# A change to a kernel

A Trainium2 kernel in Tile. Each change is traced through the code before it is run; then its result is given, and at the end why.

## The inputs

From the reference program:

~~~python
kernel_name = 'mk_adj_preln_d2_adj_256_8f8e17'
def setup_inputs(seed: int = 0):
    np.random.seed(seed)
    _w = jnp.asarray
    def _rec_inputs():
        import jax
        import jax.numpy as jnp
        _gk = jax.random.key(seed)
        x = -0.0005207 + 1.001 * jax.random.normal(jax.random.fold_in(_gk, 1), (8, 2048, 256), jnp.float32)
        _w = (1.0 + jnp.arange(2048, dtype=jnp.float32)) ** -0.5
        _w = _w / _w.mean()
        _pij = jnp.clip(0.0078125 * _w[:, None] * _w[None, :], 0.0, 1.0)
        _a = jax.random.uniform(jax.random.fold_in(_gk, 2), (2048, 2048)) < _pij
        adj = _a.astype(jnp.int32)
        return x, adj
    x, adj = _rec_inputs()
    def _L0_gnn_setup():
        import jax, jax.numpy as jnp
        import numpy as np
        import math
        CHUNK = 256
        NUM_HEADS = 4
        EPS = 1e-05
        key = jax.random.key(seed)
        ks = jax.random.split(key, 12)
        B, N, F = (4, 2048, 256)
        x = jax.random.normal(ks[0], (B, N, F), dtype=jnp.float32)
        adj_matrix = jax.random.randint(ks[1], (N, N), 0, 2, dtype=jnp.int32)
        s = 1.0 / math.sqrt(F)
        Wq = jax.random.normal(ks[2], (F, F), dtype=jnp.float32) * s
        bq = jnp.zeros((F,), dtype=jnp.float32)
        Wk = jax.random.normal(ks[3], (F, F), dtype=jnp.float32) * s
        bk = jnp.zeros((F,), dtype=jnp.float32)
        Wv = jax.random.normal(ks[4], (F, F), dtype=jnp.float32) * s
        bv = jnp.zeros((F,), dtype=jnp.float32)
        Wo = jax.random.normal(ks[5], (F, F), dtype=jnp.float32) * s
        bo = jnp.zeros((F,), dtype=jnp.float32)
        gamma = jnp.ones((F,), dtype=jnp.float32)
        beta = jnp.zeros((F,), dtype=jnp.float32)
        return {'x': x, 'adj_matrix': adj_matrix, 'Wq': Wq, 'bq': bq, 'Wk': Wk, 'bk': bk, 'Wv': Wv, 'bv': bv, 'Wo': Wo, 'bo': bo, 'gamma': gamma, 'beta': beta}
    _L0_gnn_all = _L0_gnn_setup()
    _L0_gnn_in = {k: v for k, v in _L0_gnn_all.items() if k in ('Wq', 'bq', 'Wk', 'bk', 'Wv', 'bv', 'Wo', 'bo', 'gamma', 'beta', )}
    del _L0_gnn_all
    def _L1_gnn_setup():
        import jax, jax.numpy as jnp
        import numpy as np
        IN_F = 256
        OUT_F = 256
        ALPHA = 0.01
        NEG_INF = -1000000000.0
        key = jax.random.key(seed)
        k_inp, k_adj, k_W, k_a = jax.random.split(key, 4)
        inp = jax.random.normal(k_inp, (8, 2048, IN_F), dtype=jnp.float32)
        adj = jax.random.randint(k_adj, (2048, 2048), 0, 2, dtype=jnp.int32)
        gain = 1.414
        lim_W = gain * np.sqrt(6.0 / (IN_F + OUT_F))
        W = jax.random.uniform(k_W, (IN_F, OUT_F), minval=-lim_W, maxval=lim_W, dtype=jnp.float32)
        lim_a = gain * np.sqrt(6.0 / (2 * OUT_F + 1))
        a = jax.random.uniform(k_a, (2 * OUT_F, 1), minval=-lim_a, maxval=lim_a, dtype=jnp.float32)
        return {'inp': inp, 'adj': adj, 'W': W, 'a': a}
    _L1_gnn_all = _L1_gnn_setup()
    _L1_gnn_in = {k: v for k, v in _L1_gnn_all.items() if k in ('W', 'a', )}
    del _L1_gnn_all
    return {
        "x": x,
        "adj": adj,
        "L0_gnn_Wq": _L0_gnn_in["Wq"],
        "L0_gnn_bq": _L0_gnn_in["bq"],
        "L0_gnn_Wk": _L0_gnn_in["Wk"],
        "L0_gnn_bk": _L0_gnn_in["bk"],
        "L0_gnn_Wv": _L0_gnn_in["Wv"],
        "L0_gnn_bv": _L0_gnn_in["bv"],
        "L0_gnn_Wo": _L0_gnn_in["Wo"],
        "L0_gnn_bo": _L0_gnn_in["bo"],
        "L0_gnn_gamma": _L0_gnn_in["gamma"],
        "L0_gnn_beta": _L0_gnn_in["beta"],
        "L1_gnn_W": _L1_gnn_in["W"],
        "L1_gnn_a": _L1_gnn_in["a"],
    }
~~~

## The kernel

This version passes the check below.

~~~python
from contextlib import ExitStack
import concourse.bass as bass
import concourse.tile as tile
from concourse import mybir
from concourse.masks import make_identity
from concourse._compat import with_exitstack
F32 = mybir.dt.float32
BF16 = mybir.dt.bfloat16
I32 = mybir.dt.int32
I8 = mybir.dt.int8
AF = mybir.ActivationFunctionType
ALU = mybir.AluOpType
AX = mybir.AxisListType
PSUM = bass.MemoryType.PSUM
P = 128
EPS = 1e-5
HEADS = 4
CHUNK = 256
CLIP = 10.0
SLOPE = 0.01
SHIFT = 30.0
@with_exitstack
def gnn_two_layers(
    ctx: ExitStack,
    tc: tile.TileContext,
    x: bass.AP,
    adj: bass.AP,
    wq: bass.AP,
    bq: bass.AP,
    wk: bass.AP,
    bk: bass.AP,
    wv: bass.AP,
    bv: bass.AP,
    wo: bass.AP,
    bo: bass.AP,
    gamma: bass.AP,
    beta: bass.AP,
    w1: bass.AP,
    a1: bass.AP,
    out: bass.AP,
):
    nc = tc.nc
    B, N, F = x.shape
    FC = F // P
    DH = F // HEADS
    NP = HEADS // 2
    NT = N // P
    NB = 512
    TB = NB // P
    NNB = N // NB
    NCH = N // CHUNK
    KT = CHUNK // P
    SC = float(DH) ** 0.5
    assert F == 256 and DH == 64 and N % NB == 0 and KT == 2
    const = ctx.enter_context(tc.tile_pool(name="const", bufs=1))
    xpool = ctx.enter_context(tc.tile_pool(name="xpool", bufs=2))
    small = ctx.enter_context(tc.tile_pool(name="small", bufs=4))
    ps = ctx.enter_context(tc.tile_pool(name="ps", bufs=2, space=PSUM))
    def ps_s():
        return ps.tile([P, 2, 512], F32, tag="s", name="ps_s")
    def ps_m():
        return ps.tile([P, 512], F32, tag="m", name="ps_m", bufs=4)
    nc.scalar.preload_act_table_set("natural_log_exp_and_others")
    ident = const.tile([P, P], F32, name="ident")
    make_identity(nc, ident)
    ident_b = const.tile([P, P], BF16, name="ident_b")
    nc.vector.tensor_copy(ident_b, ident)
    neghalf = const.tile([P, TB], F32, name="neghalf")
    nc.gpsimd.memset(neghalf, -0.5)
    negshift = const.tile([P, 1], F32, name="negshift")
    nc.gpsimd.memset(negshift, -SHIFT)
    ones = const.tile([P, DH], F32, name="ones")
    nc.gpsimd.memset(ones, 1.0)
    def row_bcast(pool, src, name):
        t = pool.tile([P, F], F32, name=name)
        nc.sync.dma_start(t, bass.AP(tensor=src.tensor, offset=src.offset, ap=[[0, P], [1, F]]))
        return t
    def column(src, name):
        t = const.tile([P, FC], F32, name=name)
        nc.sync.dma_start(t, src.rearrange("(c p) -> p c", p=P))
        return t
    def load_x(b, nb, tag, bufs):
        t = xpool.tile([P, TB, F], F32, tag=tag, name=tag, bufs=bufs)
        nc.sync.dma_start(t, x[b, nb * NB:(nb + 1) * NB, :].rearrange("(t p) f -> p t f", p=P))
        return t
    bq_c = column(bq, "bq_c")
    bk_c = column(bk, "bk_c")
    bv_r = row_bcast(const, bv, "bv_r")
    wqT = const.tile([P, FC, F], F32, name="wqT")
    wkT = const.tile([P, FC, F], F32, name="wkT")
    wvT = const.tile([P, FC, F], F32, name="wvT")
    woT = const.tile([P, FC, F], F32, name="woT")
    w1s = const.tile([P, FC, F + 2], F32, name="w1s")
    bounds = [const.tile([P, NT, NB], I8, name=f"bound{nb}") for nb in range(NNB)]
    lone = const.tile([P, NT], F32, name="lone")
    g = const.tile([P, NT, F + 1], F32, name="g")
    nc.gpsimd.memset(g[:, :, F:F + 1], 1.0)
    with tc.tile_pool(name="setup", bufs=2) as setup:
        for w, wT in ((wq, wqT), (wk, wkT), (wv, wvT), (wo, woT)):
            raw = setup.tile([P, FC, F], F32, tag="raw", name="raw")
            nc.sync.dma_start(raw, w.rearrange("(c p) f -> p c f", p=P))
            pt = ps_m()
            for di in range(FC):
                for do in range(FC):
                    k = di * FC + do
                    nc.tensor.transpose(pt[:, k * P:(k + 1) * P], raw[:, do, di * P:(di + 1) * P], ident)
            nc.vector.tensor_copy(wT.rearrange("p c f -> p (c f)"), pt)
        for t in range(NT):
            rows = setup.tile([P, N], I32, tag="rows", name="rows", bufs=3)
            nc.sync.dma_start(rows, adj[t * P:(t + 1) * P, :])
            z = setup.tile([P, N], BF16, tag="z", name="z")
            nc.vector.tensor_scalar(z, rows, 0.0, None, op0=ALU.is_equal)
            junk = setup.tile([P, N], BF16, tag="junk", name="junk", bufs=1)
            nc.scalar.activation(junk, z, AF.Copy, accum_out=lone[:, t:t + 1])
            dst = bounds[t // TB]
            for half in range(NT // 8):
                pt = ps.tile([P, 8, P], BF16, tag="m", name="ps_z", bufs=4)
                for k in range(8):
                    m = half * 8 + k
                    nc.tensor.transpose(pt[:, k, :], z[:, m * P:(m + 1) * P], ident_b)
                nc.vector.tensor_scalar(
                    dst[:, half * 8:(half + 1) * 8, (t % TB) * P:(t % TB + 1) * P], pt,
                    -2.0 * CLIP * SC, CLIP * SC, op0=ALU.mult, op1=ALU.add,
                )
        nc.vector.tensor_scalar(lone, lone, float(N), None, op0=ALU.is_equal)
        nc.sync.dma_start(w1s[:, :, 0:F], w1.rearrange("(c p) f -> p c f", p=P))
        for i in range(2):
            a_r = row_bcast(setup, a1[i * F:(i + 1) * F, 0], f"a{i}_r")
            for c in range(FC):
                prod = setup.tile([P, F], F32, tag="prod", name="prod")
                nc.vector.scalar_tensor_tensor(
                    prod, w1s[:, c, 0:F], 1.0, a_r, op0=ALU.mult, op1=ALU.mult,
                    accum_out=w1s[:, c, F + i:F + i + 1],
                )
    work = ctx.enter_context(tc.tile_pool(name="work", bufs=2, reuse_waits="tile"))
    bo_r = row_bcast(const, bo, "bo_r")
    gamma_r = row_bcast(const, gamma, "gamma_r")
    beta_r = row_bcast(const, beta, "beta_r")
    def norm_stats(t4, mv, tiles):
        for t in tiles:
            stats = small.tile([P, 6], F32, tag="stats", name="stats")
            nc.vector.bn_stats(stats, t4[:, t, :])
            nc.vector.bn_aggr(mv[:, t, :], stats)
    def norm_power(mv, rn):
        ve = small.tile([P, TB], F32, tag="ve", name="ve")
        nc.vector.tensor_scalar_add(ve, mv[:, :, 1], EPS)
        nc.gpsimd.tensor_tensor(rn[:, 0, :], ve, neghalf, op=ALU.pow)
    def norm_shift(mv, rn):
        nc.vector.scalar_tensor_tensor(
            rn[:, 1, :], mv[:, :, 0], -1.0, rn[:, 0, :], op0=ALU.mult, op1=ALU.mult
        )
    def norm_tiles(tag, bufs):
        mv = small.tile([P, TB, 2], F32, tag="mv", name="mv")
        rn = small.tile([P, 2, TB], F32, tag=tag, name=tag, bufs=bufs)
        return mv, rn
    def normed(t4, rn, t2):
        hn = work.tile([P, 2, F], F32, tag="hn", name="hn", bufs=3)
        for i in range(2):
            t = 2 * t2 + i
            nc.scalar.activation(
                hn[:, i, :], t4[:, t, :], AF.Relu, bias=rn[:, 1, t:t + 1], scale=rn[:, 0, t:t + 1]
            )
        return hn
    def transposed(hns, c):
        pt = ps_m()
        for t in range(TB):
            nc.tensor.transpose(pt[:, t * P:(t + 1) * P], hns[t // 2][:, t % 2, c * P:(c + 1) * P], ident)
        return pt
    class Projection:
        def __init__(self, b):
            self.b = b
            self.q = self.k = self.v = None
            self.x, self.mv, self.rn, self.hns, self.hT = {}, {}, {}, {}, {}
        def load(self, nb):
            self.x[nb] = load_x(self.b, nb, "xp", 2)
            self.mv[nb], self.rn[nb] = norm_tiles("krn", 2 * NNB)
        def stats(self, nb, tiles):
            norm_stats(self.x[nb], self.mv[nb], tiles)
            if tiles[-1] == TB - 1:
                norm_power(self.mv[nb], self.rn[nb])
        def shift(self, nb):
            norm_shift(self.mv[nb], self.rn[nb])
        def norm(self, nb, t2):
            self.hns.setdefault(nb, []).append(normed(self.x[nb], self.rn[nb], t2))
        def turn(self, nb, c):
            if c == 0:
                self.hT[nb] = work.tile([P, FC, NB], F32, tag="hT", name="hT")
            pt = transposed(self.hns[nb], c)
            if c == 0:
                nc.vector.tensor_copy(self.hT[nb][:, 0, :], pt)
            else:
                nc.scalar.activation(self.hT[nb][:, 1, :], pt, AF.Copy)
        def tiles(self):
            self.q = [work.tile([P, N], F32, tag=f"q{i}", name=f"q{i}", bufs=1) for i in range(NP)]
            self.k = [work.tile([P, N], F32, tag=f"k{i}", name=f"k{i}", bufs=1) for i in range(NP)]
        def qk(self, nb):
            cols = slice(nb * NB, (nb + 1) * NB)
            for w, b_c, dst in ((wqT, bq_c, self.q), (wkT, bk_c, self.k)):
                for do in range(FC):
                    pp = ps_m()
                    for di in range(FC):
                        nc.tensor.matmul(
                            pp, w[:, di, do * P:(do + 1) * P], self.hT[nb][:, di, :],
                            start=di == 0, stop=di == FC - 1,
                        )
                    nc.scalar.activation(dst[do][:, cols], pp, AF.Identity, bias=b_c[:, do:do + 1])
        def values(self, nb):
            if self.v is None:
                self.v = work.tile([P, NT, F], F32, tag="v", name="v", bufs=1)
            for t2 in range(TB // 2):
                pp = ps_m()
                for i in range(2):
                    t = 2 * t2 + i
                    for di in range(FC):
                        nc.tensor.matmul(
                            pp[:, i * F:(i + 1) * F], self.hT[nb][:, di, t * P:(t + 1) * P], wvT[:, di, :],
                            start=di == 0, stop=di == FC - 1,
                        )
                t0 = nb * TB + 2 * t2
                nc.vector.tensor_tensor(
                    self.v[:, t0:t0 + 2, :], pp.rearrange("p (i f) -> p i f", i=2),
                    bv_r[:, None, :].to_broadcast([P, 2, F]), op=ALU.add,
                )
        def ready(self, nb):
            self.load(nb)
            self.stats(nb, range(TB))
            self.shift(nb)
            for t2 in range(TB // 2):
                self.norm(nb, t2)
            for c in range(FC):
                self.turn(nb, c)
    class Attention:
        STEPS = [(nb, p, j) for nb in range(NNB) for p in range(NP) for j in range(NCH)]
        def __init__(self, proj):
            self.q, self.k, self.v = proj.q, proj.k, proj.v
            self.es, self.both, self.num, self.rz, self.ctxT = {}, {}, {}, {}, {}
        def front(self, n):
            nb, p, j = self.STEPS[n]
            ss = []
            for kt in range(KT):
                mt = j * KT + kt
                s = ps_s()
                for i in range(2):
                    nc.tensor.matmul(
                        s[:, i, :], self.k[p][i * DH:(i + 1) * DH, mt * P:(mt + 1) * P],
                        self.q[p][i * DH:(i + 1) * DH, nb * NB:(nb + 1) * NB], start=True, stop=True,
                    )
                ss.append(s)
            es = self.es[n] = []
            for kt in range(KT):
                mt = j * KT + kt
                e = work.tile([P, 2, NB], F32, tag="e", name="e", bufs=6)
                nc.vector.scalar_tensor_tensor(
                    e, ss[kt], -CLIP * SC, bounds[nb][:, mt, :][:, None, :].to_broadcast([P, 2, NB]),
                    op0=ALU.max, op1=ALU.min,
                )
                nc.scalar.activation(e, e, AF.Exp, scale=1.0 / SC)
                es.append(e)
            both = self.both[n] = work.tile([P, 2, NB], F32, tag="both", name="both")
            nc.gpsimd.tensor_tensor(both, es[0], es[1], op=ALU.add)
        def back(self, n):
            nb, p, j = self.STEPS[n]
            es, both = self.es.pop(n), self.both.pop(n)
            num = self.num[n] = ps_m()
            for kt in range(KT):
                for i in range(2):
                    h = 2 * p + i
                    nc.tensor.matmul(
                        num[i * DH:(i + 1) * DH, :], self.v[:, j * KT + kt, h * DH:(h + 1) * DH],
                        es[kt][:, i, :], start=kt == 0, stop=kt == KT - 1,
                    )
            total = ps_m()
            for i in range(2):
                nc.tensor.matmul(total[i * DH:(i + 1) * DH, :], ones, both[:, i, :], start=True, stop=True)
            rz = self.rz[n] = work.tile([P, NB], F32, tag="rz", name="rz", bufs=3)
            nc.scalar.activation(rz, total, AF.Ln)
            nc.scalar.activation(rz, rz, AF.Exp, scale=-1.0)
        def close(self, n):
            nb, p, j = self.STEPS[n]
            num, rz = self.num.pop(n), self.rz.pop(n)
            if (p, j) == (0, 0):
                self.ctxT[nb] = work.tile([P, NP, NB], F32, tag="ctx", name="ctxT")
            dst = self.ctxT[nb][:, p, :]
            if j == 0:
                nc.vector.tensor_tensor(dst, num, rz, op=ALU.mult)
            else:
                nc.vector.tensor_tensor(rz, num, rz, op=ALU.mult)
                nc.gpsimd.tensor_tensor(dst, dst, rz, op=ALU.add)
    class Between:
        def __init__(self, nb, proj, attention, sd, sums):
            self.nb, self.proj, self.attention, self.sd, self.sums = nb, proj, attention, sd, sums
            self.hn0, self.pp, self.hns = {}, {}, []
        def load(self):
            self.x4 = load_x(self.proj.b, self.nb, "x", NNB)
        def residual(self, t2):
            self.hn0[t2] = normed(self.x4, self.proj.rn[self.nb], t2)
        def output(self, t2):
            ctxT = self.attention.ctxT[self.nb]
            pp = self.pp[t2] = ps_m()
            for i in range(2):
                t = 2 * t2 + i
                for c in range(FC):
                    nc.tensor.matmul(
                        pp[:, i * F:(i + 1) * F], ctxT[:, c, t * P:(t + 1) * P], woT[:, c, :],
                        start=c == 0, stop=c == FC - 1,
                    )
        def take(self, t2):
            if t2 == 0:
                self.o4 = work.tile([P, TB, F], F32, tag="o4", name="o4", bufs=1)
                self.mv, self.rn = norm_tiles("rn", 4)
            nc.vector.tensor_tensor(
                self.o4[:, 2 * t2:2 * t2 + 2, :], self.pp[t2].rearrange("p (i f) -> p i f", i=2),
                self.hn0[t2], op=ALU.add,
            )
        def bias(self):
            nc.vector.tensor_tensor(
                self.o4, self.o4, bo_r[:, None, :].to_broadcast([P, TB, F]), op=ALU.add
            )
        def stats(self, tiles):
            norm_stats(self.o4, self.mv, tiles)
            if tiles[-1] == TB - 1:
                norm_power(self.mv, self.rn)
        def scaled(self, t):
            o = self.o4[:, t, :]
            nc.vector.scalar_tensor_tensor(o, o, self.mv[:, t, 0:1], gamma_r, op0=ALU.subtract, op1=ALU.mult)
            nc.vector.scalar_tensor_tensor(o, o, self.rn[:, 0, t:t + 1], beta_r, op0=ALU.mult, op1=ALU.add)
        def add(self, t2):
            two = slice(2 * t2, 2 * t2 + 2)
            nc.gpsimd.tensor_tensor(self.x4[:, two, :], self.x4[:, two, :], self.o4[:, two, :], op=ALU.add)
        def stats1(self, tiles):
            if tiles[0] == 0:
                self.mv1, self.rn1 = norm_tiles("rn", 4)
            norm_stats(self.x4, self.mv1, tiles)
            if tiles[-1] == TB - 1:
                norm_power(self.mv1, self.rn1)
        def shift1(self):
            norm_shift(self.mv1, self.rn1)
        def norm1(self, t2):
            self.hns.append(normed(self.x4, self.rn1, t2))
        def turn1(self, c):
            self.pt = transposed(self.hns, c)
        def keep1(self, c):
            if c == 0:
                self.hT = work.tile([P, FC, NB], F32, tag="hT", name="hT")
            nc.scalar.activation(
                self.hT[:, c, :], self.pt, AF.Copy, accum_out=self.sums[:, self.nb, c:c + 1]
            )
        def values(self, t):
            pp = self.pp[t] = ps_m()
            for di in range(FC):
                nc.tensor.matmul(
                    pp[:, 0:F + 2], self.hT[:, di, t * P:(t + 1) * P], w1s[:, di, :],
                    start=di == 0, stop=di == FC - 1,
                )
        def keep(self, t):
            pp = self.pp[t]
            at = self.nb * TB + t
            nc.scalar.activation(g[:, at, 0:F], pp[:, 0:F], AF.Copy)
            nc.vector.tensor_copy(self.sd[:, :, at], pp[:, F:F + 2])
        def beside(self):
            return {
                0: [self.load],
                2: [lambda: self.residual(0), lambda: self.output(0)],
                3: [lambda: self.take(0), lambda: self.residual(1), lambda: self.output(1)],
                4: [lambda: self.take(1), self.bias],
                5: [lambda: self.stats(range(0, 2))],
                6: [lambda: self.stats(range(2, 4))],
                7: [lambda: self.scaled(0), lambda: self.scaled(1), lambda: self.add(0)],
                8: [lambda: self.scaled(2), lambda: self.scaled(3), lambda: self.add(1)],
                9: [lambda: self.stats1(range(0, 2))],
                10: [lambda: self.stats1(range(2, 4))],
                11: [self.shift1, lambda: self.norm1(0), lambda: self.norm1(1)],
                12: [lambda: self.turn1(0)],
                13: [lambda: self.keep1(0), lambda: self.turn1(1)],
                14: [lambda: self.keep1(1), lambda: self.values(0)],
                15: [lambda: self.keep(0), lambda: self.values(1)],
                16: [lambda: self.keep(1), lambda: self.values(2)],
                17: [lambda: self.keep(2), lambda: self.values(3)],
                18: [lambda: self.keep(3)],
            }
    class Layer1:
        def __init__(self, b, xs, sd, sums):
            self.b, self.xs, self.sd, self.sums = b, xs, sd, sums
            self.src = {}
        def mean(self):
            hsum = small.tile([P, FC], F32, tag="hsum", name="hsum")
            nc.vector.tensor_reduce(hsum, self.sums.rearrange("p n c -> p c n"), AX.X, ALU.add)
            pm = ps_m()[:, 0:F]
            for c in range(FC):
                nc.tensor.matmul(
                    pm, hsum[:, c:c + 1].to_broadcast([P, P]), w1s[:, c, 0:F], start=c == 0, stop=c == FC - 1
                )
            self.average = work.tile([P, F], F32, tag="mean", name="mean", bufs=1)
            nc.scalar.activation(self.average, pm, AF.Relu, scale=1.0 / N)
        def targets(self):
            self.cd = small.tile([P, 2, NT], F32, tag="cd", name="cd", bufs=2)
            nc.scalar.activation(self.cd[:, 0, :], self.sd[:, 1, :], AF.Exp)
            nc.scalar.activation(self.cd[:, 1, :], self.sd[:, 1, :], AF.Exp, scale=SLOPE, bias=negshift)
        def sources(self, nb):
            pt = ps_m() if nb < 2 or nb % 2 else ps_s()[:, 0, :]
            for i in range(TB):
                t = TB * nb + i
                nc.tensor.transpose(
                    pt[:, i * P:(i + 1) * P], self.sd[:, 0, t:t + 1].to_broadcast([P, P]), ident
                )
            self.src[nb] = work.tile([P, NB], F32, tag="src", name="src")
            nc.scalar.activation(self.src[nb], pt, AF.Exp, scale=1.0 - SLOPE, bias=negshift)
        def weights(self, nb, j2):
            w = work.tile([P, 2, NB], F32, tag="e", name="w", bufs=6)
            for i in range(2):
                j = 2 * j2 + i
                nc.vector.tensor_scalar(
                    w[:, i, :], self.src[nb], self.cd[:, 0, j:j + 1], self.cd[:, 1, j:j + 1],
                    op0=ALU.mult, op1=ALU.max,
                )
            nc.vector.scalar_tensor_tensor(
                w, bounds[nb][:, 2 * j2:2 * j2 + 2, :], 0.0, w, op0=ALU.is_gt, op1=ALU.mult
            )
            return w
        def accumulators(self, nb):
            if nb % 2 == 0:
                return [a[:, i, :] for a in (ps_s(), ps_s()) for i in range(2)]
            return [ps_m() for _ in range(TB)]
        def products(self, accs, w, j2):
            for i in range(2):
                j = 2 * j2 + i
                for t in range(TB):
                    nc.tensor.matmul(
                        accs[t][:, 0:F + 1], w[:, i, t * P:(t + 1) * P], g[:, j, :],
                        start=j == 0, stop=j == NT - 1,
                    )
        def finish(self, nb, accs):
            x4 = self.xs[nb]
            for t in range(TB):
                acc = accs[t]
                rz = small.tile([P, 1], F32, tag="rz1", name="rz1")
                nc.vector.tensor_scalar(rz, acc[:, F:F + 1], 1e-37, None, op0=ALU.max)
                nc.vector.reciprocal(rz, rz)
                r = work.tile([P, F], F32, tag="r", name="r")
                nc.scalar.activation(r, acc[:, 0:F], AF.Relu, scale=rz)
                nc.vector.scalar_tensor_tensor(
                    r, self.average, lone[:, nb * TB + t:nb * TB + t + 1], r, op0=ALU.mult, op1=ALU.add
                )
                nc.gpsimd.tensor_tensor(x4[:, t, :], x4[:, t, :], r, op=ALU.add)
            nc.sync.dma_start(out[self.b, nb * NB:(nb + 1) * NB, :].rearrange("(t p) f -> p t f", p=P), x4)
    E = mybir.EngineType
    ctx.enter_context(tc.manual_schedule(engines={E.PE, E.DVE, E.Activation, E.Pool}))
    STEPS = len(Attention.STEPS)
    PER = STEPS // NNB
    proj = Projection(0)
    proj.tiles()
    for nb in range(NNB):
        proj.ready(nb)
        proj.qk(nb)
        proj.values(nb)
    att = Attention(proj)
    att.front(0)
    for b in range(B):
        sd = small.tile([P, 2, NT], F32, tag="sd", name="sd", bufs=2)
        sums = small.tile([P, NNB, FC], F32, tag="sums", name="sums", bufs=2)
        blocks = [Between(nb, proj, att, sd, sums) for nb in range(NNB)]
        todo = {}
        for nb in range(NNB - 1):
            for at, work_ in blocks[nb].beside().items():
                todo.setdefault((nb + 1) * PER + at, []).extend(work_)
        last = blocks[NNB - 1]
        todo.setdefault(STEPS - 4, []).append(last.load)
        ahead = Projection(b + 1) if b + 1 < B else None
        if ahead:
            for at, work_ in {
                10: [lambda: ahead.load(0)],
                6: [lambda: ahead.stats(0, range(0, 2))],
                5: [lambda: ahead.stats(0, range(2, 4)), lambda: ahead.load(1)],
                4: [lambda: ahead.shift(0)],
                2: [lambda: ahead.norm(0, 0), lambda: ahead.norm(0, 1), lambda: ahead.stats(1, range(0, 2))],
                1: [lambda: ahead.turn(0, 0), lambda: ahead.stats(1, range(2, 4))],
                0: [lambda: ahead.turn(0, 1)],
            }.items():
                todo.setdefault(STEPS - at, []).extend(work_)
        for n in range(1, STEPS + 1):
            if n < STEPS:
                att.front(n)
            att.back(n - 1)
            if n >= 2:
                att.close(n - 2)
            for do in todo.get(n, ()):
                do()
        for n in range(STEPS + 1, STEPS + 3):
            for do in todo.get(n, ()):
                do()
        last.residual(0)
        last.residual(1)
        att.close(STEPS - 1)
        if ahead:
            ahead.tiles()
            ahead.qk(0)
            ahead.shift(1)
            ahead.norm(1, 0)
            ahead.norm(1, 1)
        last.output(0)
        last.output(1)
        last.take(0)
        last.take(1)
        last.bias()
        last.stats(range(TB))
        if ahead:
            ahead.values(0)
            ahead.turn(1, 0)
            ahead.turn(1, 1)
        for t in range(TB):
            last.scaled(t)
            if t % 2:
                last.add(t // 2)
        if ahead:
            ahead.load(2)
            ahead.qk(1)
            ahead.stats(2, range(TB))
            ahead.values(1)
        last.stats1(range(TB))
        last.shift1()
        if ahead:
            ahead.shift(2)
            ahead.norm(2, 0)
            ahead.norm(2, 1)
            ahead.turn(2, 0)
            ahead.turn(2, 1)
            ahead.load(3)
            ahead.stats(3, range(TB))
            ahead.qk(2)
        last.norm1(0)
        last.norm1(1)
        if ahead:
            ahead.values(2)
        last.turn1(0)
        last.keep1(0)
        last.turn1(1)
        last.keep1(1)
        if ahead:
            ahead.shift(3)
            ahead.norm(3, 0)
            ahead.norm(3, 1)
            ahead.turn(3, 0)
            ahead.turn(3, 1)
        for t in range(TB):
            last.values(t)
            last.keep(t)
        one = Layer1(b, [blk.x4 for blk in blocks], sd, sums)
        if ahead:
            ahead.qk(3)
        one.targets()
        one.sources(0)
        one.sources(1)
        if ahead:
            ahead.values(3)
        one.mean()
        pieces = [(nb, j2) for nb in range(NNB) for j2 in range(NT // 2)]
        ws, accs, done = {}, {}, None
        for i in range(2):
            ws[i] = one.weights(*pieces[i])
        for i, (nb, j2) in enumerate(pieces):
            if i + 2 < len(pieces):
                ws[i + 2] = one.weights(*pieces[i + 2])
            if j2 == 0:
                accs[nb] = one.accumulators(nb)
            if j2 == 2 and nb + 1 < NNB and nb + 1 not in one.src:
                one.sources(nb + 1)
            one.products(accs[nb], ws.pop(i), j2)
            if j2 == 1 and nb > 0:
                one.finish(nb - 1, accs.pop(nb - 1))
            if ahead and i == len(pieces) - 3:
                proj = ahead
                att = Attention(proj)
                att.front(0)
        one.finish(NNB - 1, accs.pop(NNB - 1))
_INS = [
    "x", "adj", "L0_gnn_Wq", "L0_gnn_bq", "L0_gnn_Wk", "L0_gnn_bk", "L0_gnn_Wv", "L0_gnn_bv",
    "L0_gnn_Wo", "L0_gnn_bo", "L0_gnn_gamma", "L0_gnn_beta", "L1_gnn_W", "L1_gnn_a",
]
def kernel(**inputs):
    import numpy as _np
    import concourse.bacc as _bacc
    import concourse.tile as _tile
    from concourse import mybir as _mybir
    from concourse.bass_utils import run_bass_kernel_spmd as _run
    nc = _bacc.Bacc("TRN2", target_bir_lowering=False, num_devices=1)
    arrays, args = {}, []
    for name in _INS:
        a = _np.ascontiguousarray(inputs[name])
        arrays[f"in_{name}_dram"] = a
        args.append(nc.dram_tensor(f"in_{name}_dram", a.shape, _mybir.dt.from_np(a.dtype), kind="ExternalInput").ap())
    shape = tuple(arrays["in_x_dram"].shape)
    args.append(nc.dram_tensor("out_0_dram", shape, F32, kind="ExternalOutput").ap())
    with _tile.TileContext(nc) as tc:
        gnn_two_layers(tc, *args)
    r = _run(nc, [arrays], core_ids=[0])
    return r.results[0]["out_0_dram"]
~~~

## The check

Each version is built for the chip and then run in the instruction-level simulator with its race detector on. The run must end, and the outputs must be finite and agree with the reference within bounds. A version can fail by a data race, a semaphore race, a deadlock, NaN or inf, wrong values, a read of memory that it has not written, or a refusal by the build. The simulator fills memory that was never written with NaN and refuses most reads of bytes that still belong to an earlier tile. Tile gives a tile its slot at its first write; tiles of one tag take their slots in the order in which the code first writes them, while other ready work may be reordered; a deadlock over slots is found when the kernel is built.

## Change 1, to the kernel above

~~~diff
--- before.py
+++ after.py
@@ -61,6 +61,7 @@
     def ps_m():
         return ps.tile([P, 512], F32, tag="m", name="ps_m", bufs=4)
     nc.scalar.preload_act_table_set("natural_log_exp_and_others")
+    work = ctx.enter_context(tc.tile_pool(name="work", bufs=2, reuse_waits="tile"))
     ident = const.tile([P, P], F32, name="ident")
     make_identity(nc, ident)
     ident_b = const.tile([P, P], BF16, name="ident_b")
@@ -71,9 +72,21 @@
     nc.gpsimd.memset(negshift, -SHIFT)
     ones = const.tile([P, DH], F32, name="ones")
     nc.gpsimd.memset(ones, 1.0)
-    def row_bcast(pool, src, name):
-        t = pool.tile([P, F], F32, name=name)
-        nc.sync.dma_start(t, bass.AP(tensor=src.tensor, offset=src.offset, ap=[[0, P], [1, F]]))
+    wqT = const.tile([P, FC, F], F32, name="wqT")
+    wkT = const.tile([P, FC, F], F32, name="wkT")
+    wvT = const.tile([P, FC, F], F32, name="wvT")
+    woT = const.tile([P, FC, F], F32, name="woT")
+    w1s = const.tile([P, FC, F + 2], F32, name="w1s")
+    bounds = [const.tile([P, NT, NB], I8, name=f"bound{nb}") for nb in range(NNB)]
+    lone = const.tile([P, NT], F32, name="lone")
+    missing = const.tile([P, NT, 2], F32, name="missing")
+    g = const.tile([P, NT, F + 1], F32, name="g")
+    nc.gpsimd.memset(g[:, :, F:F + 1], 1.0)
+    def row(src):
+        return bass.AP(tensor=src.tensor, offset=src.offset, ap=[[0, P], [1, F]])
+    def row_bcast(src, name):
+        t = const.tile([P, F], F32, name=name)
+        nc.sync.dma_start(t, row(src))
         return t
     def column(src, name):
         t = const.tile([P, FC], F32, name=name)
@@ -83,66 +96,66 @@
         t = xpool.tile([P, TB, F], F32, tag=tag, name=tag, bufs=bufs)
         nc.sync.dma_start(t, x[b, nb * NB:(nb + 1) * NB, :].rearrange("(t p) f -> p t f", p=P))
         return t
-    bq_c = column(bq, "bq_c")
-    bk_c = column(bk, "bk_c")
-    bv_r = row_bcast(const, bv, "bv_r")
-    wqT = const.tile([P, FC, F], F32, name="wqT")
-    wkT = const.tile([P, FC, F], F32, name="wkT")
-    wvT = const.tile([P, FC, F], F32, name="wvT")
-    woT = const.tile([P, FC, F], F32, name="woT")
-    w1s = const.tile([P, FC, F + 2], F32, name="w1s")
-    bounds = [const.tile([P, NT, NB], I8, name=f"bound{nb}") for nb in range(NNB)]
-    lone = const.tile([P, NT], F32, name="lone")
-    g = const.tile([P, NT, F + 1], F32, name="g")
-    nc.gpsimd.memset(g[:, :, F:F + 1], 1.0)
-    with tc.tile_pool(name="setup", bufs=2) as setup:
-        for w, wT in ((wq, wqT), (wk, wkT), (wv, wvT), (wo, woT)):
-            raw = setup.tile([P, FC, F], F32, tag="raw", name="raw")
-            nc.sync.dma_start(raw, w.rearrange("(c p) f -> p c f", p=P))
-            pt = ps_m()
-            for di in range(FC):
-                for do in range(FC):
-                    k = di * FC + do
-                    nc.tensor.transpose(pt[:, k * P:(k + 1) * P], raw[:, do, di * P:(di + 1) * P], ident)
-            nc.vector.tensor_copy(wT.rearrange("p c f -> p (c f)"), pt)
-        for t in range(NT):
-            rows = setup.tile([P, N], I32, tag="rows", name="rows", bufs=3)
-            nc.sync.dma_start(rows, adj[t * P:(t + 1) * P, :])
-            z = setup.tile([P, N], BF16, tag="z", name="z")
-            nc.vector.tensor_scalar(z, rows, 0.0, None, op0=ALU.is_equal)
-            junk = setup.tile([P, N], BF16, tag="junk", name="junk", bufs=1)
-            nc.scalar.activation(junk, z, AF.Copy, accum_out=lone[:, t:t + 1])
-            dst = bounds[t // TB]
-            for half in range(NT // 8):
-                pt = ps.tile([P, 8, P], BF16, tag="m", name="ps_z", bufs=4)
-                for k in range(8):
-                    m = half * 8 + k
-                    nc.tensor.transpose(pt[:, k, :], z[:, m * P:(m + 1) * P], ident_b)
-                nc.vector.tensor_scalar(
-                    dst[:, half * 8:(half + 1) * 8, (t % TB) * P:(t % TB + 1) * P], pt,
-                    -2.0 * CLIP * SC, CLIP * SC, op0=ALU.mult, op1=ALU.add,
-                )
+    def hn_tile(name="hn"):
+        return work.tile([P, 2, F], F32, tag="hn", name=name, bufs=5)
+    def load_weight(w):
+        raw = hn_tile("raw")
+        nc.sync.dma_start(raw, w.rearrange("(c p) f -> p c f", p=P))
+        return raw
+    def turn_weight(raw, wT):
+        pt = ps_m()
+        for di in range(FC):
+            for do in range(FC):
+                k = di * FC + do
+                nc.tensor.transpose(pt[:, k * P:(k + 1) * P], raw[:, do, di * P:(di + 1) * P], ident)
+        nc.vector.tensor_copy(wT.rearrange("p c f -> p (c f)"), pt)
+    HALF = N // 2
+    def load_rows(t, half):
+        rows = xpool.tile([P, HALF], I32, tag="x", name="rows", bufs=NNB)
+        nc.sync.dma_start(rows, adj[t * P:(t + 1) * P, half * HALF:(half + 1) * HALF])
+        return rows
+    def missing_of(rows, t, half):
+        z = work.tile([P, HALF], BF16, tag="hn", name="z", bufs=5)
+        nc.vector.tensor_scalar(
+            z, rows, 0.0, 0.0, op0=ALU.is_equal, op1=ALU.add, accum_out=missing[:, t, half:half + 1]
+        )
+        return z
+    def turn_missing(z):
+        pt = ps.tile([P, 8, P], BF16, tag="m", name="ps_z", bufs=4)
+        for k in range(8):
+            nc.tensor.transpose(pt[:, k, :], z[:, k * P:(k + 1) * P], ident_b)
+        return pt
+    def keep_bounds(pt, t, half):
+        nc.scalar.activation(
+            bounds[t // TB][:, half * 8:(half + 1) * 8, (t % TB) * P:(t % TB + 1) * P], pt, AF.Copy,
+            scale=-2.0 * CLIP * SC, bias=CLIP * SC,
+        )
+    def find_lone():
+        nc.vector.tensor_reduce(lone, missing, AX.X, ALU.add)
         nc.vector.tensor_scalar(lone, lone, float(N), None, op0=ALU.is_equal)
-        nc.sync.dma_start(w1s[:, :, 0:F], w1.rearrange("(c p) f -> p c f", p=P))
-        for i in range(2):
-            a_r = row_bcast(setup, a1[i * F:(i + 1) * F, 0], f"a{i}_r")
-            for c in range(FC):
-                prod = setup.tile([P, F], F32, tag="prod", name="prod")
-                nc.vector.scalar_tensor_tensor(
-                    prod, w1s[:, c, 0:F], 1.0, a_r, op0=ALU.mult, op1=ALU.mult,
-                    accum_out=w1s[:, c, F + i:F + i + 1],
-                )
-    work = ctx.enter_context(tc.tile_pool(name="work", bufs=2, reuse_waits="tile"))
-    bo_r = row_bcast(const, bo, "bo_r")
-    gamma_r = row_bcast(const, gamma, "gamma_r")
-    beta_r = row_bcast(const, beta, "beta_r")
+    def adjacency(t0):
+        got = {}
+        parts = [(t0 + i, half) for i in range(TB) for half in range(2)]
+        def load(i):
+            got[i] = load_rows(*parts[i])
+        def find(i):
+            got[i] = missing_of(got[i], *parts[i])
+        def turn(i):
+            got[i] = turn_missing(got[i])
+        def keep(i):
+            keep_bounds(got.pop(i), *parts[i])
+        todo = {}
+        for i in range(len(parts)):
+            for at, piece in ((2 * i - 4, load), (2 * i, find), (2 * i, turn), (2 * i + 1, keep)):
+                todo.setdefault(at, []).append(lambda piece=piece, i=i: piece(i))
+        return todo
     def norm_stats(t4, mv, tiles):
         for t in tiles:
             stats = small.tile([P, 6], F32, tag="stats", name="stats")
             nc.vector.bn_stats(stats, t4[:, t, :])
             nc.vector.bn_aggr(mv[:, t, :], stats)
     def norm_power(mv, rn):
-        ve = small.tile([P, TB], F32, tag="ve", name="ve")
+        ve = small.tile([P, TB], F32, tag="ve", name="ve", bufs=2)
         nc.vector.tensor_scalar_add(ve, mv[:, :, 1], EPS)
         nc.gpsimd.tensor_tensor(rn[:, 0, :], ve, neghalf, op=ALU.pow)
     def norm_shift(mv, rn):
@@ -154,7 +167,7 @@
         rn = small.tile([P, 2, TB], F32, tag=tag, name=tag, bufs=bufs)
         return mv, rn
     def normed(t4, rn, t2):
-        hn = work.tile([P, 2, F], F32, tag="hn", name="hn", bufs=3)
+        hn = hn_tile()
         for i in range(2):
             t = 2 * t2 + i
             nc.scalar.activation(
@@ -173,8 +186,9 @@
             self.x, self.mv, self.rn, self.hns, self.hT = {}, {}, {}, {}, {}
         def load(self, nb):
             self.x[nb] = load_x(self.b, nb, "xp", 2)
-            self.mv[nb], self.rn[nb] = norm_tiles("krn", 2 * NNB)
         def stats(self, nb, tiles):
+            if tiles[0] == 0:
+                self.mv[nb], self.rn[nb] = norm_tiles("krn", 2 * NNB)
             norm_stats(self.x[nb], self.mv[nb], tiles)
             if tiles[-1] == TB - 1:
                 norm_power(self.mv[nb], self.rn[nb])
@@ -221,14 +235,6 @@
                     self.v[:, t0:t0 + 2, :], pp.rearrange("p (i f) -> p i f", i=2),
                     bv_r[:, None, :].to_broadcast([P, 2, F]), op=ALU.add,
                 )
-        def ready(self, nb):
-            self.load(nb)
-            self.stats(nb, range(TB))
-            self.shift(nb)
-            for t2 in range(TB // 2):
-                self.norm(nb, t2)
-            for c in range(FC):
-                self.turn(nb, c)
     class Attention:
         STEPS = [(nb, p, j) for nb in range(NNB) for p in range(NP) for j in range(NCH)]
         def __init__(self, proj):
@@ -320,13 +326,24 @@
             norm_stats(self.o4, self.mv, tiles)
             if tiles[-1] == TB - 1:
                 norm_power(self.mv, self.rn)
-        def scaled(self, t):
-            o = self.o4[:, t, :]
-            nc.vector.scalar_tensor_tensor(o, o, self.mv[:, t, 0:1], gamma_r, op0=ALU.subtract, op1=ALU.mult)
-            nc.vector.scalar_tensor_tensor(o, o, self.rn[:, 0, t:t + 1], beta_r, op0=ALU.mult, op1=ALU.add)
-        def add(self, t2):
-            two = slice(2 * t2, 2 * t2 + 2)
-            nc.gpsimd.tensor_tensor(self.x4[:, two, :], self.x4[:, two, :], self.o4[:, two, :], op=ALU.add)
+        def shift(self):
+            norm_shift(self.mv, self.rn)
+        def scaled(self):
+            for t in range(TB):
+                o = self.o4[:, t, :]
+                nc.scalar.activation(
+                    o, o, AF.Identity, bias=self.rn[:, 1, t:t + 1], scale=self.rn[:, 0, t:t + 1]
+                )
+        def gamma(self):
+            nc.vector.tensor_tensor(
+                self.o4, self.o4, gamma_r[:, None, :].to_broadcast([P, TB, F]), op=ALU.mult
+            )
+        def beta(self):
+            nc.vector.tensor_tensor(
+                self.o4, self.o4, beta_r[:, None, :].to_broadcast([P, TB, F]), op=ALU.add
+            )
+        def add(self):
+            nc.gpsimd.tensor_tensor(self.x4, self.x4, self.o4, op=ALU.add)
         def stats1(self, tiles):
             if tiles[0] == 0:
                 self.mv1, self.rn1 = norm_tiles("rn", 4)
@@ -362,28 +379,30 @@
                 0: [self.load],
                 2: [lambda: self.residual(0), lambda: self.output(0)],
                 3: [lambda: self.take(0), lambda: self.residual(1), lambda: self.output(1)],
-                4: [lambda: self.take(1), self.bias],
-                5: [lambda: self.stats(range(0, 2))],
-                6: [lambda: self.stats(range(2, 4))],
-                7: [lambda: self.scaled(0), lambda: self.scaled(1), lambda: self.add(0)],
-                8: [lambda: self.scaled(2), lambda: self.scaled(3), lambda: self.add(1)],
-                9: [lambda: self.stats1(range(0, 2))],
-                10: [lambda: self.stats1(range(2, 4))],
-                11: [self.shift1, lambda: self.norm1(0), lambda: self.norm1(1)],
-                12: [lambda: self.turn1(0)],
-                13: [lambda: self.keep1(0), lambda: self.turn1(1)],
-                14: [lambda: self.keep1(1), lambda: self.values(0)],
-                15: [lambda: self.keep(0), lambda: self.values(1)],
-                16: [lambda: self.keep(1), lambda: self.values(2)],
-                17: [lambda: self.keep(2), lambda: self.values(3)],
-                18: [lambda: self.keep(3)],
+                4: [lambda: self.take(1)],
+                5: [self.bias],
+                6: [lambda: self.stats(range(0, 2))],
+                7: [lambda: self.stats(range(2, 4))],
+                8: [self.shift, self.scaled],
+                9: [self.gamma],
+                10: [self.beta, self.add],
+                11: [lambda: self.stats1(range(0, 2))],
+                12: [lambda: self.stats1(range(2, 4))],
+                13: [self.shift1, lambda: self.norm1(0), lambda: self.norm1(1)],
+                14: [lambda: self.turn1(0)],
+                15: [lambda: self.keep1(0), lambda: self.turn1(1)],
+                16: [lambda: self.keep1(1), lambda: self.values(0)],
+                17: [lambda: self.keep(0), lambda: self.values(1)],
+                18: [lambda: self.keep(1), lambda: self.values(2)],
+                19: [lambda: self.keep(2), lambda: self.values(3)],
+                20: [lambda: self.keep(3)],
             }
     class Layer1:
         def __init__(self, b, xs, sd, sums):
             self.b, self.xs, self.sd, self.sums = b, xs, sd, sums
             self.src = {}
         def mean(self):
-            hsum = small.tile([P, FC], F32, tag="hsum", name="hsum")
+            hsum = small.tile([P, FC], F32, tag="hsum", name="hsum", bufs=1)
             nc.vector.tensor_reduce(hsum, self.sums.rearrange("p n c -> p c n"), AX.X, ALU.add)
             pm = ps_m()[:, 0:F]
             for c in range(FC):
@@ -403,7 +422,7 @@
                 nc.tensor.transpose(
                     pt[:, i * P:(i + 1) * P], self.sd[:, 0, t:t + 1].to_broadcast([P, P]), ident
                 )
-            self.src[nb] = work.tile([P, NB], F32, tag="src", name="src")
+            self.src[nb] = work.tile([P, NB], F32, tag="hn", name="src", bufs=5)
             nc.scalar.activation(self.src[nb], pt, AF.Exp, scale=1.0 - SLOPE, bias=negshift)
         def weights(self, nb, j2):
             w = work.tile([P, 2, NB], F32, tag="e", name="w", bufs=6)
@@ -448,97 +467,165 @@
     STEPS = len(Attention.STEPS)
     PER = STEPS // NNB
     proj = Projection(0)
+    raws = {}
+    proj.load(0)
+    for name, w in (("q", wq), ("k", wk), ("v", wv)):
+        raws[name] = load_weight(w)
+    bq_c = column(bq, "bq_c")
+    bk_c = column(bk, "bk_c")
+    bv_r = row_bcast(bv, "bv_r")
+    proj.load(1)
+    first = [(t, half) for t in range(TB) for half in range(2)]
+    rows = {i: load_rows(*first[i]) for i in range(4)}
+    proj.stats(0, range(TB))
+    for name, wT in (("q", wqT), ("k", wkT), ("v", wvT)):
+        turn_weight(raws[name], wT)
+    proj.shift(0)
+    proj.norm(0, 0)
+    proj.norm(0, 1)
+    proj.turn(0, 0)
+    proj.turn(0, 1)
     proj.tiles()
+    bo_r = row_bcast(bo, "bo_r")
+    gamma_r = row_bcast(gamma, "gamma_r")
+    beta_r = row_bcast(beta, "beta_r")
     for nb in range(NNB):
-        proj.ready(nb)
+        if nb + 1 < NNB:
+            proj.stats(nb + 1, range(TB))
+            proj.shift(nb + 1)
+            proj.norm(nb + 1, 0)
+            proj.norm(nb + 1, 1)
+        for i in (2 * nb, 2 * nb + 1):
+            pt = turn_missing(missing_of(rows.pop(i), *first[i]))
+            keep_bounds(pt, *first[i])
+            if i + 4 < len(first):
+                rows[i + 4] = load_rows(*first[i + 4])
         proj.qk(nb)
+        if nb + 1 < NNB:
+            proj.turn(nb + 1, 0)
+            proj.turn(nb + 1, 1)
+        if nb + 2 < NNB:
+            proj.load(nb + 2)
         proj.values(nb)
+    def layer1_weight():
+        nc.sync.dma_start(w1s[:, :, 0:F], w1.rearrange("(c p) f -> p c f", p=P))
+    def layer1_vector(i):
+        a_r = work.tile([P, F], F32, tag="r", name="a_r")
+        nc.sync.dma_start(a_r, row(a1[i * F:(i + 1) * F, 0]))
+        prod = hn_tile("prod")
+        for c in range(FC):
+            nc.vector.scalar_tensor_tensor(
+                prod[:, c, :], w1s[:, c, 0:F], 1.0, a_r, op0=ALU.mult, op1=ALU.mult,
+                accum_out=w1s[:, c, F + i:F + i + 1],
+            )
+    once = {
+        1: [lambda: raws.update(o=load_weight(wo)), layer1_weight],
+        4: [lambda: turn_weight(raws["o"], woT)],
+        5: [lambda: layer1_vector(0)],
+        6: [lambda: layer1_vector(1)],
+        NNB * PER - PER: [find_lone],
+    }
+    for nb in range(1, NNB):
+        for at, pieces in adjacency(nb * TB).items():
+            once.setdefault(max((nb - 1) * PER + at, 0), []).extend(pieces)
+    for piece in once.pop(0):
+        piece()
     att = Attention(proj)
     att.front(0)
     for b in range(B):
         sd = small.tile([P, 2, NT], F32, tag="sd", name="sd", bufs=2)
         sums = small.tile([P, NNB, FC], F32, tag="sums", name="sums", bufs=2)
         blocks = [Between(nb, proj, att, sd, sums) for nb in range(NNB)]
+        last = blocks[NNB - 1]
+        ahead = Projection(b + 1) if b + 1 < B else None
         todo = {}
+        def at(n, *pieces):
+            todo.setdefault(n, []).extend(pieces)
         for nb in range(NNB - 1):
-            for at, work_ in blocks[nb].beside().items():
-                todo.setdefault((nb + 1) * PER + at, []).extend(work_)
-        last = blocks[NNB - 1]
-        todo.setdefault(STEPS - 4, []).append(last.load)
-        ahead = Projection(b + 1) if b + 1 < B else None
-        if ahead:
-            for at, work_ in {
-                10: [lambda: ahead.load(0)],
-                6: [lambda: ahead.stats(0, range(0, 2))],
-                5: [lambda: ahead.stats(0, range(2, 4)), lambda: ahead.load(1)],
-                4: [lambda: ahead.shift(0)],
-                2: [lambda: ahead.norm(0, 0), lambda: ahead.norm(0, 1), lambda: ahead.stats(1, range(0, 2))],
-                1: [lambda: ahead.turn(0, 0), lambda: ahead.stats(1, range(2, 4))],
-                0: [lambda: ahead.turn(0, 1)],
-            }.items():
-                todo.setdefault(STEPS - at, []).extend(work_)
+            for n, pieces in blocks[nb].beside().items():
+                at((nb + 1) * PER + n, *pieces)
+        if b == 0:
+            for n, pieces in once.items():
+                at(n, *pieces)
+        at(STEPS - 6, last.load)
+        at(STEPS, lambda: last.residual(0), lambda: last.residual(1))
+        if ahead:
+            for nb in range(NNB):
+                start = 2 + PER * nb - (nb > 0)
+                if nb == 0:
+                    ahead.load(0)
+                else:
+                    at(start - 8, lambda nb=nb: ahead.load(nb))
+                at(start, lambda nb=nb: ahead.stats(nb, range(0, 2)))
+                at(start + 1, lambda nb=nb: ahead.stats(nb, range(2, 4)))
+                at(start + 2, lambda nb=nb: ahead.shift(nb))
+            at(STEPS - 11, lambda: ahead.load(0))
+            at(STEPS - 10, lambda: ahead.load(1))
+            at(STEPS - 5, lambda: ahead.norm(0, 0))
+            at(STEPS - 4, lambda: ahead.norm(0, 1))
+            at(STEPS - 3, lambda: ahead.turn(0, 0))
+            at(STEPS - 2, lambda: ahead.turn(0, 1))
         for n in range(1, STEPS + 1):
             if n < STEPS:
                 att.front(n)
             att.back(n - 1)
             if n >= 2:
                 att.close(n - 2)
-            for do in todo.get(n, ()):
-                do()
-        for n in range(STEPS + 1, STEPS + 3):
-            for do in todo.get(n, ()):
-                do()
-        last.residual(0)
-        last.residual(1)
+            for piece in todo.pop(n, ()):
+                piece()
+        late = [piece for n in sorted(todo) for piece in todo[n]]
+        def some(k):
+            for _ in range(min(k, len(late))):
+                late.pop(0)()
         att.close(STEPS - 1)
         if ahead:
-            ahead.tiles()
-            ahead.qk(0)
-            ahead.shift(1)
             ahead.norm(1, 0)
             ahead.norm(1, 1)
+            ahead.tiles()
+            some(2)
+            ahead.qk(0)
+        some(2)
         last.output(0)
         last.output(1)
         last.take(0)
         last.take(1)
         last.bias()
         last.stats(range(TB))
-        if ahead:
-            ahead.values(0)
+        some(2)
+        if ahead:
+            ahead.load(2)
             ahead.turn(1, 0)
             ahead.turn(1, 1)
-        for t in range(TB):
-            last.scaled(t)
-            if t % 2:
-                last.add(t // 2)
-        if ahead:
-            ahead.load(2)
+            ahead.values(0)
+        last.shift()
+        last.scaled()
+        last.gamma()
+        last.beta()
+        last.add()
+        some(len(late))
+        if ahead:
+            ahead.norm(2, 0)
+            ahead.norm(2, 1)
+            ahead.load(3)
             ahead.qk(1)
-            ahead.stats(2, range(TB))
-            ahead.values(1)
         last.stats1(range(TB))
         last.shift1()
         if ahead:
-            ahead.shift(2)
-            ahead.norm(2, 0)
-            ahead.norm(2, 1)
             ahead.turn(2, 0)
             ahead.turn(2, 1)
-            ahead.load(3)
-            ahead.stats(3, range(TB))
-            ahead.qk(2)
+            ahead.values(1)
         last.norm1(0)
         last.norm1(1)
         if ahead:
-            ahead.values(2)
+            ahead.norm(3, 0)
+            ahead.norm(3, 1)
+            ahead.qk(2)
         last.turn1(0)
         last.keep1(0)
         last.turn1(1)
         last.keep1(1)
         if ahead:
-            ahead.shift(3)
-            ahead.norm(3, 0)
-            ahead.norm(3, 1)
+            ahead.values(2)
             ahead.turn(3, 0)
             ahead.turn(3, 1)
         for t in range(TB):
~~~

### Trace

1. Hunks in order.
- `work` opens at the top; `setup` goes.
- Const tiles move up; new `missing` [P,16,2].
- Raw weights, `z` [P,1024] BF16, `prod` and `src` join tag "hn" (bufs 5, 2 KiB each). `rows` [P,1024] I32 joins tag "x" (bufs 4, 4 KiB).
- `missing_of` gains `accum_out`; `keep_bounds` moves to ScalarE; `find_lone` and the `adjacency` schedule are new.
- `ve` gets 2 bufs and `hsum` 1; "krn" and "mv" tiles are now made in `stats`.
- The layer norm splits into shift, scaled, gamma, beta, add; `beside` runs to 20.
- New prologue, `once`, an ahead schedule that loads each x block twice, and a tail with `late`.
STEPS=64, PER=16. Compute engines keep program order under `manual_schedule`.

2. SBUF per partition, in KiB. The adjacency and weights no longer have their own pool.
- const: ident .5, ident_b .25, ones .25, four wT 8, w1s ~2.03, bounds 32, g ~16.06, four rows 4, small items ~.35; about 63.5.
- xpool: 24.
- work: hn 10, hT 8, q/k 32, v 16, e 24, both 8, rz 6, ctx 8, o4 4, mean 1, r 2; total 119.
- small: krn 256 B, rn 128, mv 128, stats 128, ve 64, sd 256, sums 64, hsum 32, cd 256, rz1 128; about 1.4.
The sum is about 208 against the roughly 208 usable that the Trainium skill's "SBUF — State Buffer" gives. The passing version had hn 6 plus src 4, the same 10, so work is unchanged. Growth is `missing`, 128 B. The shrink in bytes is ve 2×32 plus hsum 3×32, 160 at 32-byte padding. The net is not upward, and the 43 KiB `setup` pool is gone. Space holds.

3. Prologue slots. Tag "hn": raw q,k,v take three slots and hn(0,0), hn(0,1) take two. At nb=0, norm(1,0) and norm(1,1) reuse raw q,k, z0 reuses raw v, and z1 reuses hn(0,0); all their readers come earlier. At nb=1, live tiles are hn(2,0), hn(2,1), z2, z3, at most four. Tag "x": rows 0–3 load first, and rows i+4 loads after `missing_of(rows i)`. Tag "xp": load(2) at the end of nb=0 follows norm(0,·), and load(3) follows norm(2's predecessor), norm(1,·). `stats(2)` at nb=1 reads load(2). No wait points forward.

4. Adjacency timing in batch 0. For nb=1, loads fall at 2i−4 = −4, −2, 0, clamped to key 0, then 2…10. Finds fall at 0…14 and keeps at 1…15. `once.pop(0)` runs load0, find0, turn0, load1, load2, in insertion order of `todo`: keys −4, 0, 1, −2. Key 0 holds find0, turn0, load2, and key −2 appends load1 afterwards. All are valid, since find1 is at 2. `bounds[1]` is finished at step 15, issued after front(15); front(16) is its first reader. nb=2 keeps end at 31 and nb=3 at 47. `find_lone` at 48 follows the last find at 46, and `lone` is first read in `finish`. All 16×2 entries of `missing` are written before that.

5. Does tag "x" run out in batch 0? Rows are live four steps, from load 2i−4 to find 2i. At one step the order is beside pieces, then once pieces; load(i+2) at key 2i is appended after find(i), since i ascends.
- Steps 16–31: x4 of block 0 is held from 16. nb=2 rows load at 12…26 and nb=3 rows at 28…42.
- The merge for step 28: nb=2's find6 comes first, then nb=3's load0. At most two rows are live after each step, and two before it.
- Step 32: x4(1) loads first, with x4(0) and two rows live; four slots. Then find frees one and a load takes it.
- Step 34–42: x0, x1, two rows; each load waits on the find issued just before it.
- Step 48: rows are done at 46, x4(2) fits. Step 58: x4(3) fits.
Slots come from the free pool, so the count of four suffices without a cycle.

6. PSUM tag "m", four slots. In steady state, back(n−1) takes num(n−1) and total while num(n−2) is live until close(n−2), which is three. `ps_z` from step n lives to keep at n+1, the fourth. Is a beside tile held across the same step? Finds are at even steps, held into the next odd step.
- output(0) at offset 2 is held until take(0) at 3. So at step 18, `pp` from output(0) and `ps_z` of nb=2 find1 (16+2) are both allocated.
- After close(16) at step 18, num(17) is live, then pp0, then ps_z: three.
- Step 19, back(18): num(18) takes the fourth slot. `total` needs a fifth.
- Who can free one? num(17) is freed by close(17) on VectorE, later in program order but on another engine. It needs rz(17), computed in step 18, and its VectorE predecessors are front(19)'s clamps, which need only the "s" tiles and "e" slots. TensorE has issued front(19) before back(18). So close(17) runs, frees num(17), and `total` proceeds.
- ScalarE's Ln for step 18 waits on `total`; close(17) does not depend on it.
That count also revises the steady state: only two slots are strictly pinned by back. With pp0 and ps_z held, take(0) sits behind close(17) on VectorE and also runs. No cycle.

7. "e" and "hn" in those steps. Step 1: raw o lives until turn at 4. z is consumed in its own step. hn0(0) lives 18→19. norm1 pairs at offset 13 live to 15. For block 2 that is steps 61–63, while ahead.norm(0,·) at 59, 60 lives to 62: four tiles. Step 64 residuals come after both pairs are freed. In the tail, two residuals plus norm(1,0), norm(1,1) make four, freed by take and turn(1). Later, norm(2) pair, then turn(2), last.norm1 pair, norm(3) pair: four. `src` has at most two or three live. Five slots are enough.

8. "hT", two slots. ahead hT0 is written at 61 and Between block 2's hT at step 63 (keep1(0)). Block 1's hT, from 47, ends with values(3) at 51. The late pieces are keys 65–68: keep0, values1, keep1, values2, keep2, values3, keep3; the third some(2) gives keep2 and values3. turn(1,0) then needs a slot: block 2's hT readers are all issued earlier, so it frees. turn(2,0) takes hT0's slot after values(0). keep1(0) of last needs a slot with hT1 and hT2: hT1 is freed after qk(1) and values(1), earlier. turn(3) follows values(2). Closed.

9. Double loads. ahead x is loaded for stats at 0, 9, 25, 41, with stats at 2, 17, 33, 49 and shift by 51; reloads come at 53 and 54. load(0) at 53 follows stats(3) at 50. Tail load(2) follows norm(0); load(3) follows norm(1). "krn": four current plus four ahead, eight slots. "mv": ahead mv lives three steps beside Between's, within four. At b≥1, Between loads on "x" wait for earlier output DMAs, which were issued before.

10. Values and operands. `scaled` gives o·rstd − mean·rstd, then gamma and beta, which equals the old formula. `keep_bounds` maps z=1 to −80 and z=0 to 80, exact in I8, with immediate scale and bias on a Copy reading BF16 PSUM, a legal read. The Trainium skill does not say whether an int8 ScalarE output or `accum_out` from an int32 input is refused. The accumulator is fp32 with `op1=ALU.add`, counts up to 1024. `w1s` columns F, F+1 are written at 5–6, first read at 32; `woT` at 4, read at 18.

11. No certain fault is found. The riskiest new access is the "m" pressure at steps 18–19 with `ps_z`, closed by close(n−2) freeing `num` on VectorE. Space and the int8 activation are lesser risks. The forecast is a pass.

Verdict before the run: it passes the check (chance of passing: 62 in 100).

### Result

The version deadlocked.

~~~text
DeadlockException: Deadlock detected!
Tile rows_1977 (needed by I-1978, InstDMACopy from kernel.py::115) is waiting for a slot of tag 'x' of pool 'xpool' (bufs=4); all of that tag's slots are held by rows_1785, rows_1879, x_1122, x_1772.
Tile xp_2666 (needed by I-2667, InstDMACopy from kernel.py::97) is waiting for a slot of tag 'xp' (without tag= or offset=, a tile's tag is its name) of pool 'xpool' (bufs=2); all of that tag's slots are held by xp_2165, xp_2631.
Tile ps_m_1909 (needed by I-1910, InstMatmult from kernel.py::280) is waiting for a slot of tag 'm' of pool 'ps' (bufs=4); all of that tag's slots are held by ps_m_1857, ps_m_1863, ps_m_1904, ps_z_1870.
If the tiles on a line above must be live at the same time, raise bufs= for their tag or give some of them another tag.
  line 680, in kernel: with _tile.TileContext(nc) as tc:
~~~

## Trying a fix

By count, `ps_m_1857` is likely `values(2)` of block 0, `ps_m_1863` `output(0)` of block 1, and `ps_z_1870` a bounds turn, all from step 34. In step 35 `ps_m_1904` is then `num` and the waiting `ps_m_1909` `total`. `ps_z` is freed by a ScalarE copy, and `values(2)` by a ScalarE copy and `keep(2)`'s `tensor_copy` after it; both ScalarE copies are queued behind `total`'s `Ln`. `take(0)` waits on VectorE behind `keep(2)`'s `tensor_copy`, which Tile orders after the ScalarE copy of the same bank. `num` needs `rz`, so the cycle closes. `(2 * i + 1, keep)` sets it off, with `beside` stretched to 20. The `rows_1977` and `xp_2666` waits follow from stalled VectorE reads. At most two tiles may cross a `back`; keeping bounds in the turn's own step ensures that everywhere and leaves `beside` alone.

~~~diff
--- before.py
+++ after.py
@@ -147,5 +147,5 @@
         todo = {}
         for i in range(len(parts)):
-            for at, piece in ((2 * i - 4, load), (2 * i, find), (2 * i, turn), (2 * i + 1, keep)):
+            for at, piece in ((2 * i - 4, load), (2 * i, find), (2 * i, turn), (2 * i, keep)):
                 todo.setdefault(at, []).append(lambda piece=piece, i=i: piece(i))
         return todo
~~~

Each `ps_z` is now freed before the next `back`, so step 35 begins with `num(33)`, `values(2)` and `output(0)`. `num(34)` fits, and `close(33)`, which needs nothing from `total`, frees its slot. Steps 36 and 51 also carry only two extra tiles. Bounds finish earlier and no space is added. The remaining risk is a fault hidden later: the tail's slots, the tight SBUF total, or the int8 write. A pass is likely. Chance of passing: 77 in 100.

The patched version passed the check.

The run confirms that issuing `keep` in the turn's own step ends the deadlock; no chip ran it. That cures the fault and gives up the one-step gap between `turn` and `keep` for all adjacency pieces, also at steps without pressure. "At most two tiles may cross a `back`" needs a correction: two besides the previous `num`, which crosses as well. Even so corrected, the count is sufficient and not necessary: a third tile may cross where its readers can run without `total`, as `take(0)` could if `keep(2)` did not stand before it. The run does not test which tile each message number names; no further place needs mending.

## Why change 1 failed

Rule, from the message and the code: a slot frees after its tile's last use, write or read, so under `manual_schedule`, where the compute engines keep program order, a reader that stands behind the blocked instruction, or behind one that waits for it, cannot free it; the Trainium skill's "PSUM — Partial Sum Buffer" forbids two engines on one bank and quadrant at once, reads included. Before the change `beside` ended at 18 and `setup` finished every `ps_z`, so besides `num` one tile crossed a step.

On a chip. The build stops while the instructions are being ordered, so no program exists and nothing reaches a chip.

The trace in hindsight. Step 6 asked the right question, "Is a beside tile held across the same step?", but ran only steps 18–19 and closed with "No cycle.", which is false at step 35. Block 0 is the first block there, so only `output(0)` and `ps_z` overlap. The keys run to 20 with PER=16, so offsets 16–20 of one block overlap offsets 0–4 of the next; step 8 used that spill for the tail but not for "m". "take(0) sits behind close(17) on VectorE and also runs" holds at 19; at 35 `keep(2)` stands before it.

Step 11's "closed by close(n−2) freeing `num`" holds at 18–19 but not at 35, where the next `num` takes that slot and `total` still waits. Step 2's 43 KiB for `setup` recounts to 46. Step 4's first order for `once.pop(0)`, load1 before load2, is false: key 0 holds load2 and key −2 comes after it, as its next sentence says, so load2 runs before load1; this is harmless. The patched version passed, so no second fault showed.

To carry over. When a per-block schedule grows longer than its period, or new pieces join a PSUM tag, count the tag's held tiles at the steps where two blocks' schedules overlap, not only at the first block. Then check that, for every tile that still needs a slot, some holder has readers that can all run without waiting for that tile, neither directly nor through an instruction ahead of them in their engine's order or on another engine.
